# A change to a kernel

A Trainium2 kernel in raw Bass. Each change is traced through the code before it is run; then its result is given, and at the end why.

## The kernel

This version passes the check below. Parts that the changes do not touch are left out, as marked.

~~~python
from contextlib import ExitStack
import concourse.bass as bass
from concourse import mybir
F32 = mybir.dt.float32
F16 = mybir.dt.float16
BF16 = mybir.dt.bfloat16
I32 = mybir.dt.int32
U32 = mybir.dt.uint32
ALU = mybir.AluOpType
ACT = mybir.ActivationFunctionType
AX = mybir.AxisListType
P = 128
LN_EPS = 1e-5
W_SCALE = 64.0
H = 16
LIST_TILE = 256
LIST_PAD = LIST_TILE
class Chain:
    def __init__(self, eng, sem, base=0):
        self.eng, self.sem, self.base, self.n = eng, sem, base, 0
    def __call__(self, ins):
        self.n += 1
        ins.then_inc(self.sem, 1)
        self.eng.wait_ge(self.sem, self.base + self.n)
def settle(eng, passed):
    eng.sem_inc(passed, 1)
def wait(eng, sem, value):
    if not isinstance(value, int) or value > 0:
        eng.wait_ge(sem, value)
def build(nc, x, ctx_in, tau, fside, Wq, bq, Wk, bk, Wv, bv, Wo, bo, gate_w, fc_w, proj_w, out):
    B, S, D = x.shape
    KV = ctx_in.shape[1]
    E, _, F = fc_w.shape
    DK = D // H
    N = B * S
    T = 4
    BLK = T * P
    NBLK = N // BLK
    HALVES = S // BLK
    KD = D // P
    NG = H // 4
    U = NG * T
    CAP = N + LIST_PAD
    NT = (2 * N + E * (LIST_TILE - 1)) // LIST_TILE
    DUMMY = E * CAP
    ROW = D + 2
    SUB = LIST_TILE // P
    NP = F // (2 * P)
    WE = 2 * KD * F
    MAXT = N // LIST_TILE
    CH = 512
    assert (KD, DK, SUB, F // P, NBLK) == (2, 16, 2, 8, B * HALVES) and 2 * E * 4 * CH == NBLK * U * CH
    assert E * KD * F * 2 == NBLK * U * CH
    lists = nc.dram_tensor("lists", (E * CAP + LIST_TILE, ROW), F32, kind="Internal").ap()
    with ExitStack() as es:
        def sb(name, shape, dt=F32):
            return es.enter_context(nc.sbuf_tensor(name, shape, dt))
        def sem(name):
            return es.enter_context(nc.semaphore(name))
        ps = es.enter_context(nc.psum_tensor("ps", [P, 8, 512], F32))
        SCORE, PROBT, OUTB, SUMB, ODD = [0, 1], [4, 5], 6, 7, [2, 3]
        HID, YB, XB = [0, 1, 2, 3], [4, 5], [6, 7]
        ident = sb("ident", [P, P])
        tri = sb("tri", [P, P], BF16)
        ones_bf = sb("ones_bf", [P, P], BF16)
        head_mask = sb("head_mask", [P, 2, 4])
        iota_e = sb("iota_e", [P, E])
        pad_rows = sb("pad_rows", [P, SUB, ROW])
        fcw = sb("fcw", [P, E * WE], F16)
        prw = sb("prw", [P, E * WE], F16)
        gate = sb("gate", [P, KD, E])
        wqT = sb("wqT", [P, KD, D])
        woT = sb("woT", [P, KD, D])
        bq_sb = sb("bq_sb", [P, KD])
        bk_sb = sb("bk_sb", [P, KD])
        bo_sb = sb("bo_sb", [P, D])
        tau4 = sb("tau4", [P, B])
        w_stage = sb("w_stage", [P, 2, CH])
        kT = sb("kT", [P, KD, B, KV])
        v = sb("v", [KV, B, D])
        kbd = sb("kbd", [P, KD, 2, 4, KV])
        vpad = sb("vpad", [KV, H, 2 * DK])
        ones_pad = sb("ones_pad", [KV, 2, 2 * DK])
        dparts = sb("dparts", [3, B, KV], BF16)
        tau_cur = sb("tau_cur", [P, 1])
        bq_cur = sb("bq_cur", [P, KD])
        x_in = sb("x_in", [P, T, D])
        x1 = sb("x1", [P, T, D])
        xnT = sb("xnT", [P, 2, KD, BLK])
        qT = sb("qT", [P, KD, BLK])
# ... lines 91 to 93 left out
        arena = sb("arena", [P, 4096])
        rows = sb("rows", [P, T, 2, ROW])
        stats = sb("stats", [P, T, 6])
        mv = sb("mv", [P, T, 2])
# ... lines 98 to 100 left out
        which = sb("which", [P, 2, T])
        chosen = sb("chosen", [P, 2, T, E])
        chosen_bf = sb("chosen_bf", [P, T, E], BF16)
        place_t = sb("place_t", [P, T, E])
        place = sb("place", [P, E])
        list_base = sb("list_base", [1, E])
        pos = sb("pos", [P, 2, T], I32)
        tw = sb("tw", [P, 4, T])
        row_no = sb("row_no", [P, T])
        tab_j = sb("tab_j", [1, E, MAXT])
        tab_t = sb("tab_t", [1, NT, E])
        tile_row = sb("tile_row", [1, NT], I32)
        tile_w = sb("tile_w", [1, NT], I32)
        pad_at = sb("pad_at", [1, E], I32)
        y_row = sb("y_row", [P, 2, SUB], I32)
        y_scale = sb("y_scale", [P, 2, SUB])
        w_nat = arena[:, 0:2048].rearrange("p (w m d) -> p w m d", w=4, m=KD)
        wkvT = arena[:, 2048:3072].rearrange("p (w k d) -> p w k d", w=2, k=KD)
        ctx_nat = arena[0:KV, 3072:3584].rearrange("p (b d) -> p b d", b=B)
        ctxT = arena[:, 3584:3584 + KD * B * KV].rearrange("p (k n) -> p k n", k=KD)
        bv_sb = attnT[0:KV, 0, 0:D]
        d_row = attnT[0:1, 1, 0:B * KV]
        d_rest = qT[0:1, :, 0:B * KV]
        d_bf = qT[0:1, 0, 256:512].bitcast(BF16)
        d_bf3 = xnT[0:1, 0, 0, 0:256].bitcast(BF16)[:, 0:3 * B * KV]
        probsT = arena[0:KV, :].rearrange("p (s j n) -> p s j n", s=2, j=4)
        h16 = arena[:, 0:2048].bitcast(F16).rearrange("p (s c n) -> p s c n", s=4, c=2)
        h32 = arena[:, 2048:3072].rearrange("p (s n) -> p s n", s=2)
        xT16 = arena[:, 3072:4096].bitcast(F16).rearrange("p (s c n) -> p s c n", s=2, c=2)
        x_list = rows[:, 0:2, :, :]
        tab_w = xnT[0:1, 0, :, :].rearrange("p k n -> p (k n)")[:, 0:3 * NT * E].rearrange("p (w t e) -> p w t e", w=3, e=E)
        tab_r = qT[0:1, 0, 0:2 * NT].rearrange("p (r t) -> p r t", r=2)
        tab_s = qT[0:1, 0, 64:64 + 6 * E].rearrange("p (s e) -> p s e", e=E)
        tab_jw = qT[0:1, 0, 128:128 + E * MAXT].rearrange("p (e j) -> p e j", e=E)
        y = x_in[:, :, :].rearrange("p (s h) d -> p s h d", s=2)
        ctx_loaded, w_loaded, b_loaded, f_loaded = sem("ctx_loaded"), sem("w_loaded"), sem("b_loaded"), sem("f_loaded")
        x_loaded = sem("x_loaded")
        stage_loaded = [sem("stage_loaded0"), sem("stage_loaded1")]
        out_stored = sem("out_stored")
        consts_ready = sem("consts_ready")
        setup_pe, setup_act, setup_dve = sem("setup_pe"), sem("setup_act"), sem("setup_dve")
        d_split, d_moved = sem("d_split"), sem("d_moved")
        keys_ready, values_ready, x_bias_added = sem("keys_ready"), sem("values_ready"), sem("x_bias_added")
        pool_chain, dve_setup, dve_tab = sem("pool_chain"), sem("dve_setup"), sem("dve_tab")
        dve_chain = [sem(f"dve_chain{i}") for i in range(3)]
        hid_high, pool_passed, dve_passed, sp_passed = sem("hid_high"), sem("pool_passed"), sem("dve_passed"), sem("sp_passed")
        xn_ready, tau_ready, res_loaded = sem("xn_ready"), sem("tau_ready"), sem("res_loaded")
        xT_made, xT_copied, q_made, q_ready = sem("xT_made"), sem("xT_copied"), sem("q_made"), sem("q_ready")
        scores_made, shifted, probs_ready = sem("scores_made"), sem("shifted"), sem("probs_ready")
        pT_made, pT_copied, pv_made, attn_ready = sem("pT_made"), sem("pT_copied"), sem("pv_made"), sem("attn_ready")
        o_made, x1_ready = sem("o_made"), sem("x1_ready")
        rows_ready, rows_copied, logits_made = sem("rows_ready"), sem("rows_copied"), sem("logits_made")
        gap_ready, exp_ready, chosen_ready, ranks_made = sem("gap_ready"), sem("exp_ready"), sem("chosen_ready"), sem("ranks_made")
        pos_ready, scattered, rows_free = sem("pos_ready"), sem("scattered"), sem("rows_free")
        w_high, w_rest = sem("w_high"), sem("w_rest")
        tables_ready, pads_written = sem("tables_ready"), sem("pads_written")
        list_loaded = [sem("list_loaded0"), sem("list_loaded1")]
        lx_made, lx_high, lx_rest = sem("lx_made"), sem("lx_high"), sem("lx_rest")
        hid_made, gelu_ready, hid_split, y_made, y_ready = (
            sem("hid_made"), sem("gelu_ready"), sem("hid_split"), sem("y_made"), sem("y_ready"))
        y_added, taken, adds_before = sem("y_added"), sem("taken"), sem("adds_before")
        def chunks_at(u):
            first = u - 3 + sum(d < u for d in (4, 8, 12))
            return [] if u < 3 else [first, first + 1] if u in (4, 8, 12) else [first]
        def stage_dram(e, g, t):
            if g % 2 == 0:
                k, half = divmod(t, 2)
                return fc_w[bass.ds(e, 1), k * P:(k + 1) * P, half * CH:(half + 1) * CH].rearrange("e p n -> p (e n)")
            return proj_w[bass.ds(e, 1), 2 * t * P:(2 * t + 2) * P, :].rearrange("e (h p) n -> p (e h) n", p=P)
        def stage_sb(u, g):
            s = w_stage[:, u % 2, :]
            return s if g % 2 == 0 else s.rearrange("p (h n) -> p h n", h=2)
        def split_dst(e, g, t, part):
            if g % 2 == 0:
                k, half = divmod(t, 2)
                return fcw[:, bass.ds(e * WE + (2 * k + part) * F + half * CH, CH)]
            w = prw[:, :].rearrange("p (f c n) -> p f c n", c=2, n=D)
            return w[:, bass.ds(e * (F // P) + 2 * t, 2), part, :]
        block = es.enter_context(nc.Block())
        @block.sync
        def _(sp):
# ... lines 182 to 184 left out
            sp.dma_start(d_row, fside.rearrange("(a b) k -> a (b k)", a=1)).then_inc(f_loaded, 16)
            sp.dma_start(bk_sb[:], bk.rearrange("(m p) -> p m", p=P), allow_slow_non_contiguous=True).then_inc(b_loaded, 16)
            sp.dma_start(bq_sb[:], bq.rearrange("(m p) -> p m", p=P), allow_slow_non_contiguous=True).then_inc(b_loaded, 16)
            sp.dma_start(bv_sb, bv.rearrange("(a d) -> a d", a=1).to_broadcast([KV, D])).then_inc(b_loaded, 16)
            sp.dma_start(bo_sb[:], bo.rearrange("(a d) -> a d", a=1).to_broadcast([P, D])).then_inc(b_loaded, 16)
            sp.dma_start(tau4[:], tau.rearrange("(a b) -> a b", a=1).to_broadcast([P, B])).then_inc(b_loaded, 16)
            sp.dma_start(gate[:], gate_w.rearrange("(k p) e -> p k e", p=P)).then_inc(b_loaded, 16)
            x_blk0 = x.rearrange("b s d -> (b s) d")[0:BLK, :].rearrange("(t p) d -> p t d", p=P)
            sp.dma_start(x_in[:], x_blk0).then_inc(x_loaded, 16)
            sp.wait_ge(consts_ready, 1)
            sp.dma_start(out[N:N + LIST_PAD, :].rearrange("(h p) d -> p h d", p=P), pad_rows[:, :, 0:D]).then_inc(out_stored, 16)
            sp.dma_start(lists[DUMMY:DUMMY + LIST_TILE, :].rearrange("(h p) r -> p h r", p=P), pad_rows[:]).then_inc(pads_written, 16)
            x_rows = x.rearrange("b s d -> (b s) d")
            def load_block(dst, k, loaded):
                sp.dma_start(dst[:], x_rows[bass.ds(k * BLK, BLK), :].rearrange("(t p) d -> p t d", p=P)).then_inc(loaded, 16)
            def store_x1(k):
                sp.wait_ge(x1_ready, k + 1)
                sp.dma_start(out[bass.ds(k * BLK, BLK), :].rearrange("(t p) d -> p t d", p=P), x1[:]).then_inc(out_stored, 16)
            def body(k, post=True, pre=True):
                if pre:
                    sp.wait_ge(q_made, KD * k + 1)
                    load_block(x_in, k + 1, x_loaded)
                for c in range(U):
                    g, t = divmod(c, T)
                    wait(sp, w_rest, U * k + c - 1)
                    sp.dma_start(stage_sb(c, g), stage_dram(2 * k + g // 2, g, t)).then_inc(stage_loaded[c % 2], 16)
                    if post and c == 0:
                        sp.wait_ge(q_made, KD * (k + 1))
                        settle(sp, sp_passed)
                        sp.wait_ge(out_stored, 16 * k)
                        load_block(x1, k - 1, res_loaded)
                    if post and c == 8:
                        store_x1(k - 1)
            body(0, post=False)
            with sp.Fori(1, NBLK - 1) as k:
                body(k)
            body(NBLK - 1, pre=False)
            sp.wait_ge(rows_ready, NBLK - 1)
            sp.wait_ge(out_stored, 16 * NBLK)
            load_block(x1, NBLK - 1, res_loaded)
            store_x1(NBLK - 1)
            sp.wait_ge(tables_ready, 1)
            for e in range(E):
                at = sp.value_load(pad_at[0:1, e:e + 1], min_val=e * CAP, max_val=e * CAP + N)
                sp.dma_start(lists[bass.ds(at, LIST_PAD), :].rearrange("(h p) r -> p h r", p=P), pad_rows[:]).then_inc(pads_written, 16)
            sp.wait_ge(pads_written, 16 * (E + 1))
            sp.wait_ge(scattered, 16 * 2 * T * NBLK)
            def load_tile(t, slot):
                at = sp.value_load(tile_row[0:1, bass.ds(t, 1)], min_val=0, max_val=DUMMY)
                sp.dma_start(x_list[:, slot], lists[bass.ds(at, LIST_TILE), :].rearrange("(h p) r -> p h r", p=P)).then_inc(list_loaded[slot], 16)
            load_tile(0, 0)
            load_tile(1, 1)
            with sp.Fori(0, (NT - 2) // 2) as i:
                for s in range(2):
                    sp.wait_ge(lx_made, 2 * i + s + 1)
                    sp.wait_ge(taken, 2 * i + s + 1)
                    load_tile(2 * i + s + 2, s)
            for t in range(2 + (NT - 2) // 2 * 2, NT):
                sp.wait_ge(lx_made, t - 1)
                sp.wait_ge(taken, t - 1)
                load_tile(t, t % 2)
            sp.wait_ge(out_stored, 16 * (NBLK + 1))
            sp.wait_ge(y_added, 16 * SUB * NT)
        @block.gpsimd
        def _(pool):
            link = Chain(pool, pool_chain)
            link(pool.memset(pad_rows[:], 0.0))
            link(pool.iota(pad_rows[:, :, D + 1:D + 2].bitcast(I32), pattern=[[P, SUB], [0, 1]], base=N, channel_multiplier=1))
            link(pool.memset(ident[:], 0.0))
            link(pool.affine_select(out=ident[:], in_=ident[:], compare_op=ALU.not_equal, fill=1.0, base=0,
                                    pattern=[[-1, P]], channel_multiplier=1))
            pool.sem_inc(consts_ready, 1)
            link(pool.memset(ones_bf[:], 1.0))
            link(pool.memset(tri[:], 1.0))
            link(pool.affine_select(out=tri[:], in_=tri[:], compare_op=ALU.is_gt, fill=0.0, base=0,
                                    pattern=[[1, P]], channel_multiplier=-1))
            link(pool.memset(head_mask[:], 1.0))
            link(pool.affine_select(out=head_mask[:], in_=head_mask[:], compare_op=ALU.is_ge, fill=0.0, base=0,
                                    pattern=[[-DK, 2], [-2 * DK, 4]], channel_multiplier=1))
            link(pool.affine_select(out=head_mask[:], in_=head_mask[:], compare_op=ALU.is_ge, fill=0.0, base=DK - 1,
                                    pattern=[[DK, 2], [2 * DK, 4]], channel_multiplier=-1))
            for dst, base_step in ((iota_e, 1), (place, CAP), (list_base, CAP)):
                link(pool.iota(dst[:], pattern=[[base_step, E]], base=0, channel_multiplier=0, allow_small_or_imprecise_dtypes=True))
            link(pool.iota(row_no[:], pattern=[[P, T]], base=0, channel_multiplier=1, allow_small_or_imprecise_dtypes=True))
            link(pool.iota(tab_j[:], pattern=[[0, E], [LIST_TILE, MAXT]], base=0, channel_multiplier=0, allow_small_or_imprecise_dtypes=True))
            link(pool.iota(tab_t[:], pattern=[[1, NT], [0, E]], base=0, channel_multiplier=0, allow_small_or_imprecise_dtypes=True))
            link(pool.memset(ones_pad[:], 0.0))
            link(pool.memset(vpad[:], 0.0))
            for par in range(2):
                link(pool.memset(ones_pad[:, par, par * DK:(par + 1) * DK], 1.0))
            pool.sem_inc(consts_ready, 1)
            def batch_keys(b, m):
                wait(pool, scores_made, U * HALVES * b - (0 if m or not b else U // 2))
                pool.tensor_tensor(kbd[:, m].rearrange("p a j k -> p (a j) k"),
                                   kT[:, m, b:b + 1, :].to_broadcast([P, 8, KV]),
                                   head_mask[:].rearrange("p a (j o) -> p (a j) o", o=1).to_broadcast([P, 8, KV]), ALU.mult).then_inc(keys_ready, 1)
            def batch_values(b):
                wait(pool, pv_made, NG * HALVES * b)
                for par in range(2):
                    last = pool.tensor_copy(vpad[:, par::2, par * DK:(par + 1) * DK],
                                            v[:, b, :].rearrange("p (h d) -> p h d", h=H)[:, par::2, :])
                last.then_inc(values_ready, 1)
            def weight_rest(k, c):
                g, t = divmod(c, T)
                pool.wait_ge(w_high, U * k + c + 1)
                pool.tensor_tensor(split_dst(2 * k + g // 2, g, t, 1), stage_sb(c, g), split_dst(2 * k + g // 2, g, t, 0), ALU.subtract).then_inc(w_rest, 1)
            def residual_bias(k):
                pool.wait_ge(res_loaded, 16 * (k + 1))
                pool.tensor_tensor(x1[:], x1[:], bo_sb[:].rearrange("p (o d) -> p o d", o=1).to_broadcast([P, T, D]), ALU.add).then_inc(x_bias_added, 1)
            def scatter(k):
                pool.wait_ge(rows_copied, k + 1)
                pool.wait_ge(pos_ready, k + 1)
                settle(pool, pool_passed)
                for s in range(2):
                    for t in range(T):
                        pool.indirect_dma_start(lists[:, :], bass.IndirectOffsetOnAxis(ap=pos[:, s, t:t + 1], axis=0),
                                                rows[:, t, s, :], None).then_inc(scattered, 16)
            def free_rows(k):
                pool.wait_ge(scattered, 16 * 2 * T * (k + 1))
                pool.sem_inc(rows_free, 1)
            pool.wait_ge(setup_act, 7)
            pool.wait_ge(setup_dve, 2)
            pool.sem_inc(rows_free, 1)
            for m in range(KD):
                batch_keys(0, m)
            batch_values(0)
            for k in range(NBLK):
                if k >= 2:
                    scatter(k - 2)
                if k and k % HALVES == 0:
                    batch_keys(k // HALVES, 1)
                    batch_values(k // HALVES)
                for c in range(U):
                    weight_rest(k, c)
                    if c == 2 and k >= 1:
                        residual_bias(k - 1)
                    if c == 4 and k >= 2:
                        free_rows(k - 2)
                    if c == 6 and (k + 1) % HALVES == 0 and k + 1 < NBLK:
                        batch_keys((k + 1) // HALVES, 0)
            scatter(NBLK - 2)
            residual_bias(NBLK - 1)
            free_rows(NBLK - 2)
            scatter(NBLK - 1)
            pool.wait_ge(out_stored, 16 * (NBLK + 1))
            def add_tile(t, s, first=False):
                if not first:
                    pool.wait_ge(y_added, 16 * SUB * t)
                pool.sem_inc(adds_before, 1)
                pool.wait_ge(y_ready, t + 1)
                settle(pool, pool_passed)
                for h in range(SUB):
                    pool.indirect_dma_start(out[:, :], bass.IndirectOffsetOnAxis(ap=y_row[:, s, h:h + 1], axis=0),
                                            y[:, s, h, :], None, compute_op=ALU.add).then_inc(y_added, 16)
            add_tile(0, 0, first=True)
            with pool.Fori(0, (NT - 1) // 2) as i:
                for s2 in range(2):
                    add_tile(2 * i + s2 + 1, (s2 + 1) % 2)
            pool.wait_ge(y_added, 16 * SUB * NT)
        @block.tensor
        def _(pe):
# ... lines 346 to 369 left out
            def transposed(src, n):
                for c in range(KD):
                    for t in range(T):
                        last = pe.transpose(ps[:, ODD[c], t * P:(t + 1) * P], src[:, t, c * P:(c + 1) * P], ident[:])
                    last.then_inc(xT_made, 1)
            def first_rows(k, n):
                pe.wait_ge(xn_ready, k + 1)
                transposed(x_in, n)
            def project_queries(m, n):
                pe.wait_ge(xT_copied, KD * n)
                for c in range(KD):
                    last = pe.matmul(ps[:, ODD[m], :], wqT[:, c, m * P:(m + 1) * P], xnT[:, 0, c, :], start=(c == 0), stop=(c == KD - 1))
                last.then_inc(q_made, 1)
            def scores(k, u):
                g, t = divmod(u, T)
                m, par = divmod(g, 2)
                if u % (U // 2) == 0:
                    pe.wait_ge(q_ready, KD * k + m + 1)
                    pe.wait_ge(keys_ready, KD * (k // HALVES) + m + 1)
                wait(pe, shifted, U * k + u - 1)
                o = ps[:, SCORE[u % 2], 0:4 * KV]
                pe.matmul(o, qT[:, m, t * P:(t + 1) * P], kbd[:, m, par].rearrange("p j k -> p (j k)"), start=True, stop=False)
                pe.matmul(o, ones_bf[0:3, :], dparts[:, bass.ds(k // HALVES, 1), :].to_broadcast([3, 4, KV]), start=False, stop=True).then_inc(scores_made, 1)
            def transpose_probs(k, u):
                pe.wait_ge(probs_ready, U * k + u + 1)
                wait(pe, pT_copied, U * k + u - 1)
                for j in range(4):
                    last = pe.transpose(ps[0:KV, PROBT[u % 2], j * P:(j + 1) * P], probs[:, u % 4, j, :], ident[:])
                last.then_inc(pT_made, 1)
            def weigh_values(k, g, parts=(0, 1)):
                m, par = divmod(g, 2)
                if 0 in parts:
                    pe.wait_ge(pT_copied, U * k + T * (g + 1))
                    if g == 0:
                        pe.wait_ge(values_ready, k // HALVES + 1)
                    if par == 0:
                        wait(pe, attn_ready, T * (KD * k + m))
                for part in parts:
                    for j in range(4):
# ... lines 409 to 413 left out
            def project_outputs(k, t):
                pe.wait_ge(attn_ready, T * (KD * k + 1) + t + 1)
                for m in range(KD):
                    last = pe.matmul(ps[:, ODD[t // 2], (t % 2) * D:(t % 2 + 1) * D], attnT[:, m, t * P:(t + 1) * P], woT[:, m, :],
                                     start=(m == 0), stop=(m == KD - 1))
                if t % 2:
                    last.then_inc(o_made, 1)
            def second_rows(k, n):
                pe.wait_ge(rows_ready, k + 1)
                transposed(rows[:, :, 0, :], n)
            def logits(n):
                pe.wait_ge(xT_copied, KD * n)
                for t in range(T):
                    for c in range(KD):
                        last = pe.matmul(ps[:, ODD[0], t * E:(t + 1) * E], xnT[:, 1, c, t * P:(t + 1) * P], gate[:, c, :], start=(c == 0), stop=(c == KD - 1))
                last.then_inc(logits_made, 1)
            def ranks(k):
                pe.wait_ge(chosen_ready, k + 1)
                pe.matmul(ps[:, ODD[0], 0:T * E], tri[:], chosen_bf[:].rearrange("p t e -> p (t e)"), start=True, stop=False, skip_group_check=True)
                for t in range(T - 1):
                    later = T - 1 - t
                    pe.matmul(ps[:, ODD[0], (t + 1) * E:T * E].rearrange("p (t e) -> p t e", e=E), ones_bf[:],
                              chosen_bf[:, t:t + 1, :].to_broadcast([P, later, E]), start=False, stop=(t == T - 2), skip_group_check=True)
                for t in range(T):
                    last = pe.matmul(ps[:, ODD[0], T * E:(T + 1) * E], ones_bf[:], chosen_bf[:, t, :], start=(t == 0), stop=(t == T - 1),
                                     skip_group_check=True)
                last.then_inc(ranks_made, 1)
            def body(k, post=True, pre=True):
                n_first, n_second = (2 * k + 1 if post else 2), (2 * k + 2 if pre else 2 * k + 1)
                if not post:
# ... lines 444 to 502 left out
            pe.wait_ge(tables_ready, 1)
            pe.wait_ge(w_high, NBLK * U)
            pe.wait_ge(w_rest, NBLK * U)
            def list_rows(t, s, n):
                pe.wait_ge(list_loaded[s], 16 * n)
                for k in range(KD):
                    for h in range(SUB):
                        last = pe.transpose(ps[:, XB[s], (k * SUB + h) * P:(k * SUB + h + 1) * P], x_list[:, s, h, k * P:(k + 1) * P], ident[:])
                last.then_inc(lx_made, 1)
            def hidden(t, s, step, w):
                if step == 0:
                    pe.wait_ge(lx_rest, t + 1)
                for f2 in range(2):
                    f = 2 * step + f2
                    o = ps[:, HID[step], f2 * LIST_TILE:(f2 + 1) * LIST_TILE]
                    n = 0
                    for k in range(KD):
                        for wp, xp in ((0, 0), (0, 1), (1, 0)):
                            last = pe.matmul(o, fcw[:, bass.ds(w + ((2 * k + wp) * F + f * P), P)],
                                             xT16[:, s, xp, k * LIST_TILE:(k + 1) * LIST_TILE], start=(n == 0), stop=(n == 3 * KD - 1))
                            n += 1
                last.then_inc(hid_made, 1)
            def outputs(t, s, step, w):
                pe.wait_ge(hid_split, NP * t + step + 1)
                for f2 in range(2):
                    for wp, hp in ((0, 0), (0, 1), (1, 0)):
                        for h in range(SUB):
                            first = (step, f2, wp, hp, h) == (0, 0, 0, 0, 0)
                            final = (step, f2, wp) == (NP - 1, 1, 1)
                            last = pe.matmul(ps[:, YB[s], h * D:(h + 1) * D],
                                             h16[:, step, hp, f2 * LIST_TILE + h * P:f2 * LIST_TILE + (h + 1) * P],
                                             prw[:, bass.ds(w + (2 * (2 * step + f2) + wp) * D, D)],
                                             start=first, stop=final, skip_group_check=True)
                if step == NP - 1:
                    last.then_inc(y_made, 1)
            def weights_of(t):
                return pe.value_load(tile_w[0:1, bass.ds(t, 1)], min_val=0, max_val=(E - 1) * WE)
            LAG = 2
            def tile(t, s, w_last, more=True):
                w = weights_of(t)
                for step in range(NP):
                    hidden(t, s, step, w)
                    if step == 1 and more:
                        list_rows(t + 1, 1 - s, (t + 3) // 2)
                    if step >= LAG:
                        outputs(t, s, step - LAG, w)
                    elif w_last is not None:
                        outputs(t - 1, 1 - s, NP - LAG + step, w_last)
            list_rows(0, 0, 1)
            tile(0, 0, None)
            with pe.Fori(0, (NT - 3) // 2) as i:
                for s2 in range(2):
                    tile(2 * i + (s2 + 1), 1 - s2, weights_of(2 * i + s2))
            for t in range(NT - 2, NT):
                tile(t, t % 2, weights_of(t - 1), more=t < NT - 1)
            w = weights_of(NT - 1)
            for step in range(NP - LAG, NP):
                outputs(NT - 1, (NT - 1) % 2, step, w)
        @block.scalar
        def _(act):
# ... lines 563 to 568 left out
            for m in range(KD):
                act.wait_ge(setup_pe, 6 + m)
                act.activation(kT[:, m].rearrange("p b k -> p (b k)"), ps[:, 5 + m, 0:B * KV], ACT.Identity, bias=bk_sb[:, m:m + 1]).then_inc(setup_act, 1)
            for i in range(3):
                act.wait_ge(d_split, 1)
                act.dma_start(dparts[i:i + 1, :, :].rearrange("p b k -> p (b k)"), d_bf3[:, i * B * KV:(i + 1) * B * KV]).then_inc(d_moved, 16)
            def copy_rows(n, second):
                for c in range(KD):
                    act.wait_ge(xT_made, KD * (n - 1) + c + 1)
                    act.copy(xnT[:, second, c, :], ps[:, ODD[c], :]).then_inc(xT_copied, 1)
            def copy_queries(k, m):
                if m == 0:
                    act.wait_ge(tau_ready, k + 1)
                act.wait_ge(q_made, KD * k + m + 1)
                act.activation(qT[:, m, :], ps[:, ODD[m], :], ACT.Identity, bias=bq_cur[:, m:m + 1], scale=tau_cur[:, 0:1]).then_inc(q_ready, 1)
            def exponentials(k, u):
                act.wait_ge(shifted, U * k + u + 1)
                act.activation(probs[:, u % 4], probs[:, u % 4], ACT.Exp).then_inc(probs_ready, 1)
            def copy_probs(k, u):
                act.wait_ge(pT_made, U * k + u + 1)
                g, t = divmod(u, T)
                if t == 0:
                    wait(act, pv_made, NG * k + g - 1)
                act.copy(probsT[:, g % 2, :, t * P:(t + 1) * P], ps[0:KV, PROBT[u % 2], :].rearrange("p (j n) -> p j n", j=4)).then_inc(pT_copied, 1)
            def weight_high(k, c):
                g, t = divmod(c, T)
                act.wait_ge(stage_loaded[c % 2], 16 * (U // 2 * k + c // 2 + 1))
                act.activation(split_dst(2 * k + g // 2, g, t, 0), stage_sb(c, g), ACT.Copy, scale=W_SCALE)
                act.activation(w_stage[:, c % 2, :], w_stage[:, c % 2, :], ACT.Copy, scale=W_SCALE).then_inc(w_high, 1)
            def both_rows(k):
                act.wait_ge(rows_ready, k + 1)
                act.copy(rows[:, :, 1, 0:D], rows[:, :, 0, 0:D]).then_inc(rows_copied, 1)
            def gap_exponential(k):
                act.wait_ge(gap_ready, k + 1)
                act.activation(tw[:, 1, :], tw[:, 0, :], ACT.Exp).then_inc(exp_ready, 1)
            def body(k, post=True, pre=True):
                n_first, n_second = (2 * k + 1 if post else 2), (2 * k + 2 if pre else 2 * k + 1)
                for u in range(U):
# ... lines 607 to 638 left out
            def row_high(t, s):
                act.wait_ge(lx_made, t + 1)
                act.copy(xT16[:, s, 0, :], ps[:, XB[s], :]).then_inc(lx_high, 1)
            def gelu(t, step, first=False):
                act.wait_ge(hid_made, NP * t + step + 1)
                if not (first and step < 2):
                    act.wait_ge(hid_split, NP * t + step - 1)
                act.activation(h32[:, step % 2, :], ps[:, HID[step], :], ACT.Gelu, scale=1.0 / W_SCALE).then_inc(gelu_ready, 1)
            def tile(t, s, first=False, more=True):
                for step in range(NP):
                    gelu(t, step, first)
                    if step == 1 and more:
                        row_high(t + 1, 1 - s)
            row_high(0, 0)
            tile(0, 0, first=True)
            with act.Fori(0, (NT - 3) // 2) as i:
                for s2 in range(2):
                    tile(2 * i + (s2 + 1), 1 - s2)
            for t in range(NT - 2, NT):
                tile(t, t % 2, more=t < NT - 1)
        @block.vector
        def _(dve):
# ... lines 661 to 673 left out
            DVE_CHAIN = 66
            def rows_norm(src, dst):
                def statistics(ts=range(T)):
                    for t in ts:
                        last = dve.bn_stats(stats[:, t, :], src[:, t, :])
                    link(last)
                    if T - 1 in ts:
                        settle(dve, dve_passed)
                        for t in range(T):
                            last = dve.bn_aggr(mv[:, t, :], stats[:, t, :])
                        link(last)
                def rstd():
                    var, half_bits, r, a, b = (ln[:, i, :] for i in range(5))
                    link(dve.tensor_scalar(var, mv[:, :, 1], LN_EPS, None, ALU.add))
                    link(dve.tensor_scalar(half_bits.bitcast(I32), var.bitcast(I32), 1, None, ALU.logical_shift_right))
                    link(dve.tensor_scalar(r.bitcast(I32), half_bits.bitcast(I32), -1.0, float(0x5F3759DF), ALU.mult, ALU.add))
                    for _ in range(3):
                        link(dve.scalar_tensor_tensor(out=a, in0=var, scalar=-0.5, in1=r, op0=ALU.mult, op1=ALU.mult))
                        link(dve.tensor_tensor(b, a, r, ALU.mult))
                        link(dve.scalar_tensor_tensor(out=r, in0=b, scalar=1.5, in1=r, op0=ALU.add, op1=ALU.mult))
                def scale(ready):
                    for t in range(T):
                        last = dve.tensor_scalar(dst(t), src[:, t, :], mv[:, t, 0:1], ln[:, 2, t:t + 1], ALU.subtract, ALU.mult)
                    last.then_inc(ready, 1)
                return statistics, rstd, scale
            statistics1, rstd1, scale1 = rows_norm(x_in, lambda t: x_in[:, t, :])
            statistics2, rstd2, scale2 = rows_norm(x1, lambda t: rows[:, t, 0, 0:D])
            def tau_of(k):
                wait(dve, q_ready, KD * k)
                link(dve.tensor_scalar(tau_cur[:], tau4[:, bass.ds(k // HALVES, 1)], 0.25, None, ALU.mult))
                dve.tensor_scalar(bq_cur[:], bq_sb[:], tau_cur[:, 0:1], None, ALU.mult).then_inc(tau_ready, 1)
            def shifted_scores(k, u):
                s = ps[:, SCORE[u % 2], 0:4 * KV].rearrange("p (j k) -> p j k", j=4)
                dve.wait_ge(scores_made, U * k + u + 1)
                link(dve.tensor_reduce(nmax[:, u % 2, :], s, AX.X, ALU.max, negate=True))
                wait(dve, pT_made, U * k + u - 3)
                dve.tensor_tensor(probs[:, u % 4], s, nmax[:, u % 2, :].rearrange("p (j o) -> p j o", o=1).to_broadcast([P, 4, KV]), ALU.add).then_inc(shifted, 1)
            def divide(k, m, t):
                dve.wait_ge(pv_made, NG * k + 2 * m + 2)
                n = slice(t * P, (t + 1) * P)
                link(dve.reciprocal(attnT[:, m, n], ps[:, SUMB, n]))
                dve.tensor_tensor(attnT[:, m, n], ps[:, OUTB, n], attnT[:, m, n], ALU.mult).then_inc(attn_ready, 1)
            def residual(k, i):
                if i == 0:
                    dve.wait_ge(x_bias_added, k + 1)
                dve.wait_ge(o_made, 2 * k + i + 1)
                ts = range(2 * i, 2 * i + 2)
                link(dve.tensor_tensor(x1[:, 2 * i:2 * i + 2, :], ps[:, ODD[i], :].rearrange("p (t d) -> p t d", t=2), x1[:, 2 * i:2 * i + 2, :], ALU.add))
                if i == 1:
                    dve.sem_inc(x1_ready, 1)
                    settle(dve, dve_passed)
                statistics2(ts)
# ... lines 726 to 743 left out
            def row_notes(k):
                dve.wait_ge(exp_ready, k + 1)
                link(dve.tensor_scalar(tw[:, 2, :], tw[:, 1, :], 1.0, None, ALU.add))
                link(dve.reciprocal(tw[:, 3, :], tw[:, 2, :]))
                dve.tensor_copy(rows[:, :, 0, D], tw[:, 3, :])
                dve.tensor_tensor(rows[:, :, 1, D], tw[:, 1, :], tw[:, 3, :], ALU.mult)
                for s in range(2):
                    last = dve.tensor_copy(rows[:, :, s, D + 1].bitcast(I32), row_no[:])
                link(last)
                dve.tensor_scalar(row_no[:], row_no[:], float(BLK), None, ALU.add)
            def places(k):
                dve.wait_ge(ranks_made, k + 1)
                link(dve.tensor_tensor(place_t[:], ps[:, ODD[0], 0:T * E].rearrange("p (t e) -> p t e", t=T),
                                       place[:].rearrange("p (o e) -> p o e", o=1).to_broadcast([P, T, E]), ALU.add))
                dve.tensor_tensor(place[:], ps[:, ODD[0], T * E:(T + 1) * E], place[:], ALU.add)
                for s in range(2):
                    last = dve.tensor_tensor(chosen[:, s], chosen[:, s], place_t[:], ALU.mult)
                link(last)
                for s in range(2):
                    last = dve.tensor_reduce(which[:, s, :], chosen[:, s], AX.X, ALU.add)
                link(last)
                dve.tensor_copy(pos[:], which[:]).then_inc(pos_ready, 1)
            def scale_rows(k):
                dve.wait_ge(rows_free, k + 1)
                scale2(rows_ready)
            def body(k, post=True, pre=True):
                after = {u: [] for u in range(U)}
                if pre:
# ... lines 772 to 817 left out
            link(dve.tensor_tensor(length, place[0:1, :], list_base[:], ALU.subtract))
            link(dve.tensor_tensor(tab_jw[:], length.rearrange("p (e o) -> p e o", o=1).to_broadcast([1, E, MAXT]), tab_j[:], ALU.is_gt))
            link(dve.tensor_reduce(tiles, tab_jw[:], AX.X, ALU.add))
            link(dve.tensor_tensor_scan(end, one, tiles, 0.0, ALU.mult, ALU.add))
            link(dve.tensor_tensor(begin, end, tiles, ALU.subtract))
            link(dve.tensor_scalar(shift, begin, -float(LIST_TILE), -float(DUMMY), ALU.mult, ALU.add))
            link(dve.tensor_tensor(shift, shift, list_base[:], ALU.add))
            def over_tiles(row):
                return row.rearrange("p (o e) -> p o e", o=1).to_broadcast([1, NT, E])
            dve.tensor_tensor(tab_w[:, 0], over_tiles(begin), tab_t[:], ALU.is_le)
            link(dve.tensor_tensor(tab_w[:, 1], over_tiles(end), tab_t[:], ALU.is_le))
            dve.tensor_reduce(tab_r[:, 0, :], tab_w[:, 1], AX.X, ALU.add)
            dve.tensor_tensor(tab_w[:, 0], tab_w[:, 0], tab_w[:, 1], ALU.subtract)
            link(dve.scalar_tensor_tensor(out=tab_w[:, 2], in0=tab_t[:], scalar=float(LIST_TILE), in1=over_tiles(shift), op0=ALU.mult, op1=ALU.add))
            link(dve.tensor_tensor(tab_w[:, 2], tab_w[:, 2], tab_w[:, 0], ALU.mult))
            link(dve.tensor_reduce(tab_r[:, 1, :], tab_w[:, 2], AX.X, ALU.add))
            dve.tensor_scalar(tile_row[:], tab_r[:, 1, :], float(DUMMY), None, ALU.add)
            link(dve.tensor_scalar(tile_w[:], tab_r[:, 0, :], float(E - 1), float(WE), ALU.min, ALU.mult))
            dve.sem_inc(tables_ready, 1)
            def row_rest(t, s):
                dve.wait_ge(lx_high, t + 1)
                dve.tensor_tensor(xT16[:, s, 1, :], ps[:, XB[s], :], xT16[:, s, 0, :], ALU.subtract).then_inc(lx_rest, 1)
            def take_weights(t, s, n, first=False):
                dve.wait_ge(list_loaded[s], 16 * n)
                if not first:
                    dve.wait_ge(adds_before, t)
                dve.tensor_copy(y_row[:, s, :], x_list[:, s, :, D + 1].bitcast(I32))
                dve.tensor_scalar(y_scale[:, s, :], x_list[:, s, :, D], 1.0 / W_SCALE, None, ALU.mult).then_inc(taken, 1)
            def split_hidden(t, step):
                dve.wait_ge(gelu_ready, NP * t + step + 1)
                dve.tensor_copy(h16[:, step, 0, :], h32[:, step % 2, :]).then_inc(hid_high, 1)
                dve.wait_ge(hid_high, NP * t + step + 1)
                dve.tensor_tensor(h16[:, step, 1, :], h32[:, step % 2, :], h16[:, step, 0, :], ALU.subtract).then_inc(hid_split, 1)
            def results(t, s):
                dve.wait_ge(y_made, t + 1)
                for h in range(SUB):
                    last = dve.tensor_scalar(y[:, s, h, :], ps[:, YB[s], h * D:(h + 1) * D], y_scale[:, s, h:h + 1], None, ALU.mult)
                last.then_inc(y_ready, 1)
            def tile(t, s, first=False, more=True):
                for step in range(NP):
                    split_hidden(t, step)
                    if step == 1:
                        take_weights(t, s, (t + 2) // 2, first)
                        if more:
                            row_rest(t + 1, 1 - s)
                        if not first:
                            results(t - 1, 1 - s)
# ... lines 865 to 872 left out
_INS = ['x', 'ctx_1024', 'condB_tau', 'fside_BxS2_0', 'L0_xcond_Wq', 'L0_xcond_bq', 'L0_xcond_Wk', 'L0_xcond_bk',
        'L0_xcond_Wv', 'L0_xcond_bv', 'L0_xcond_Wo', 'L0_xcond_bo', 'L0_ffn_gate_w', 'L0_ffn_fc_w', 'L0_ffn_proj_w']
def kernel(**inputs):
# ... lines 876 to 881 left out
    for name in _INS:
        a = _np.ascontiguousarray(inputs[name])
        arrays[f"in_{name}"] = a
        args.append(nc.dram_tensor(f"in_{name}", a.shape, _mybir.dt.from_np(a.dtype), kind="ExternalInput").ap())
    b, s, d = arrays["in_x"].shape
    args.append(nc.dram_tensor("out", (b * s + LIST_PAD, d), F32, kind="ExternalOutput").ap())
# ... lines 888 to 891 left out
~~~

## The check

Each version is built for the chip and then run in the instruction-level simulator with its race detector on. The run must end, and the outputs must be finite and agree with the reference within bounds. A version can fail by a data race, a semaphore race, a deadlock, NaN or inf, wrong values, a read of memory that it has not written, or a refusal by the build. The simulator fills memory that was never written with NaN and refuses most reads of bytes that still belong to an earlier tile.

## Change 1, to the kernel above

~~~diff
--- before.py
+++ after.py
@@ -48,6 +48,7 @@
     NP = F // (2 * P)
     WE = 2 * KD * F
     MAXT = N // LIST_TILE
+    STAGES = 4
     CH = 512
     assert (KD, DK, SUB, F // P, NBLK) == (2, 16, 2, 8, B * HALVES) and 2 * E * 4 * CH == NBLK * U * CH
     assert E * KD * F * 2 == NBLK * U * CH
@@ -65,7 +66,6 @@
         ones_bf = sb("ones_bf", [P, P], BF16)
         head_mask = sb("head_mask", [P, 2, 4])
         iota_e = sb("iota_e", [P, E])
-        pad_rows = sb("pad_rows", [P, SUB, ROW])
         fcw = sb("fcw", [P, E * WE], F16)
         prw = sb("prw", [P, E * WE], F16)
         gate = sb("gate", [P, KD, E])
@@ -75,7 +75,7 @@
         bk_sb = sb("bk_sb", [P, KD])
         bo_sb = sb("bo_sb", [P, D])
         tau4 = sb("tau4", [P, B])
-        w_stage = sb("w_stage", [P, 2, CH])
+        w_stage = sb("w_stage", [P, STAGES, CH])
         kT = sb("kT", [P, KD, B, KV])
         v = sb("v", [KV, B, D])
         kbd = sb("kbd", [P, KD, 2, 4, KV])
@@ -107,8 +107,6 @@
         pos = sb("pos", [P, 2, T], I32)
         tw = sb("tw", [P, 4, T])
         row_no = sb("row_no", [P, T])
-        tab_j = sb("tab_j", [1, E, MAXT])
-        tab_t = sb("tab_t", [1, NT, E])
         tile_row = sb("tile_row", [1, NT], I32)
         tile_w = sb("tile_w", [1, NT], I32)
         pad_at = sb("pad_at", [1, E], I32)
@@ -128,6 +126,10 @@
         h32 = arena[:, 2048:3072].rearrange("p (s n) -> p s n", s=2)
         xT16 = arena[:, 3072:4096].bitcast(F16).rearrange("p (s c n) -> p s c n", s=2, c=2)
         x_list = rows[:, 0:2, :, :]
+        pad_rows = x1[:, :, :].rearrange("p t d -> p (t d)")[:, 0:SUB * ROW].rearrange("p (h r) -> p h r", h=SUB)
+        tab_c = kT[0:1, :, :, :].rearrange("p m b k -> p (m b k)")
+        tab_t = tab_c[:, 0:NT * E].rearrange("p (t e) -> p t e", e=E)
+        tab_j = tab_c[:, NT * E:(NT + MAXT) * E].rearrange("p (e j) -> p e j", e=E)
         tab_w = xnT[0:1, 0, :, :].rearrange("p k n -> p (k n)")[:, 0:3 * NT * E].rearrange("p (w t e) -> p w t e", w=3, e=E)
         tab_r = qT[0:1, 0, 0:2 * NT].rearrange("p (r t) -> p r t", r=2)
         tab_s = qT[0:1, 0, 64:64 + 6 * E].rearrange("p (s e) -> p s e", e=E)
@@ -135,7 +137,7 @@
         y = x_in[:, :, :].rearrange("p (s h) d -> p s h d", s=2)
         ctx_loaded, w_loaded, b_loaded, f_loaded = sem("ctx_loaded"), sem("w_loaded"), sem("b_loaded"), sem("f_loaded")
         x_loaded = sem("x_loaded")
-        stage_loaded = [sem("stage_loaded0"), sem("stage_loaded1")]
+        stage_loaded = [sem(f"stage_loaded{i}") for i in range(STAGES)]
         out_stored = sem("out_stored")
         consts_ready = sem("consts_ready")
         setup_pe, setup_act, setup_dve = sem("setup_pe"), sem("setup_act"), sem("setup_dve")
@@ -154,6 +156,7 @@
         pos_ready, scattered, rows_free = sem("pos_ready"), sem("scattered"), sem("rows_free")
         w_high, w_rest = sem("w_high"), sem("w_rest")
         tables_ready, pads_written = sem("tables_ready"), sem("pads_written")
+        pads_made = sem("pads_made")
         list_loaded = [sem("list_loaded0"), sem("list_loaded1")]
         lx_made, lx_high, lx_rest = sem("lx_made"), sem("lx_high"), sem("lx_rest")
         hid_made, gelu_ready, hid_split, y_made, y_ready = (
@@ -168,7 +171,7 @@
                 return fc_w[bass.ds(e, 1), k * P:(k + 1) * P, half * CH:(half + 1) * CH].rearrange("e p n -> p (e n)")
             return proj_w[bass.ds(e, 1), 2 * t * P:(2 * t + 2) * P, :].rearrange("e (h p) n -> p (e h) n", p=P)
         def stage_sb(u, g):
-            s = w_stage[:, u % 2, :]
+            s = w_stage[:, u % STAGES, :]
             return s if g % 2 == 0 else s.rearrange("p (h n) -> p h n", h=2)
         def split_dst(e, g, t, part):
             if g % 2 == 0:
@@ -194,6 +197,7 @@
             sp.wait_ge(consts_ready, 1)
             sp.dma_start(out[N:N + LIST_PAD, :].rearrange("(h p) d -> p h d", p=P), pad_rows[:, :, 0:D]).then_inc(out_stored, 16)
             sp.dma_start(lists[DUMMY:DUMMY + LIST_TILE, :].rearrange("(h p) r -> p h r", p=P), pad_rows[:]).then_inc(pads_written, 16)
+            sp.wait_ge(pads_written, 16)
             x_rows = x.rearrange("b s d -> (b s) d")
             def load_block(dst, k, loaded):
                 sp.dma_start(dst[:], x_rows[bass.ds(k * BLK, BLK), :].rearrange("(t p) d -> p t d", p=P)).then_inc(loaded, 16)
@@ -206,8 +210,8 @@
                     load_block(x_in, k + 1, x_loaded)
                 for c in range(U):
                     g, t = divmod(c, T)
-                    wait(sp, w_rest, U * k + c - 1)
-                    sp.dma_start(stage_sb(c, g), stage_dram(2 * k + g // 2, g, t)).then_inc(stage_loaded[c % 2], 16)
+                    wait(sp, w_rest, U * k + c + 1 - STAGES)
+                    sp.dma_start(stage_sb(c, g), stage_dram(2 * k + g // 2, g, t)).then_inc(stage_loaded[c % STAGES], 16)
                     if post and c == 0:
                         sp.wait_ge(q_made, KD * (k + 1))
                         settle(sp, sp_passed)
@@ -224,6 +228,7 @@
             load_block(x1, NBLK - 1, res_loaded)
             store_x1(NBLK - 1)
             sp.wait_ge(tables_ready, 1)
+            sp.wait_ge(pads_made, 1)
             for e in range(E):
                 at = sp.value_load(pad_at[0:1, e:e + 1], min_val=e * CAP, max_val=e * CAP + N)
                 sp.dma_start(lists[bass.ds(at, LIST_PAD), :].rearrange("(h p) r -> p h r", p=P), pad_rows[:]).then_inc(pads_written, 16)
@@ -248,8 +253,10 @@
         @block.gpsimd
         def _(pool):
             link = Chain(pool, pool_chain)
-            link(pool.memset(pad_rows[:], 0.0))
-            link(pool.iota(pad_rows[:, :, D + 1:D + 2].bitcast(I32), pattern=[[P, SUB], [0, 1]], base=N, channel_multiplier=1))
+            def make_pads():
+                link(pool.memset(pad_rows[:], 0.0))
+                link(pool.iota(pad_rows[:, :, D + 1:D + 2].bitcast(I32), pattern=[[P, SUB], [0, 1]], base=N, channel_multiplier=1))
+            make_pads()
             link(pool.memset(ident[:], 0.0))
             link(pool.affine_select(out=ident[:], in_=ident[:], compare_op=ALU.not_equal, fill=1.0, base=0,
                                     pattern=[[-1, P]], channel_multiplier=1))
@@ -266,8 +273,6 @@
             for dst, base_step in ((iota_e, 1), (place, CAP), (list_base, CAP)):
                 link(pool.iota(dst[:], pattern=[[base_step, E]], base=0, channel_multiplier=0, allow_small_or_imprecise_dtypes=True))
             link(pool.iota(row_no[:], pattern=[[P, T]], base=0, channel_multiplier=1, allow_small_or_imprecise_dtypes=True))
-            link(pool.iota(tab_j[:], pattern=[[0, E], [LIST_TILE, MAXT]], base=0, channel_multiplier=0, allow_small_or_imprecise_dtypes=True))
-            link(pool.iota(tab_t[:], pattern=[[1, NT], [0, E]], base=0, channel_multiplier=0, allow_small_or_imprecise_dtypes=True))
             link(pool.memset(ones_pad[:], 0.0))
             link(pool.memset(vpad[:], 0.0))
             for par in range(2):
@@ -314,6 +319,10 @@
                 if k and k % HALVES == 0:
                     batch_keys(k // HALVES, 1)
                     batch_values(k // HALVES)
+                    if k // HALVES == B - 1:
+                        pool.wait_ge(keys_ready, KD * B)
+                        link(pool.iota(tab_j[:], pattern=[[0, E], [LIST_TILE, MAXT]], base=0, channel_multiplier=0, allow_small_or_imprecise_dtypes=True))
+                        link(pool.iota(tab_t[:], pattern=[[1, NT], [0, E]], base=0, channel_multiplier=0, allow_small_or_imprecise_dtypes=True))
                 for c in range(U):
                     weight_rest(k, c)
                     if c == 2 and k >= 1:
@@ -325,8 +334,10 @@
             scatter(NBLK - 2)
             residual_bias(NBLK - 1)
             free_rows(NBLK - 2)
+            pool.wait_ge(out_stored, 16 * (NBLK + 1))
+            make_pads()
+            pool.sem_inc(pads_made, 1)
             scatter(NBLK - 1)
-            pool.wait_ge(out_stored, 16 * (NBLK + 1))
             def add_tile(t, s, first=False):
                 if not first:
                     pool.wait_ge(y_added, 16 * SUB * t)
@@ -592,9 +603,9 @@
                 act.copy(probsT[:, g % 2, :, t * P:(t + 1) * P], ps[0:KV, PROBT[u % 2], :].rearrange("p (j n) -> p j n", j=4)).then_inc(pT_copied, 1)
             def weight_high(k, c):
                 g, t = divmod(c, T)
-                act.wait_ge(stage_loaded[c % 2], 16 * (U // 2 * k + c // 2 + 1))
+                act.wait_ge(stage_loaded[c % STAGES], 16 * (U // STAGES * k + c // STAGES + 1))
                 act.activation(split_dst(2 * k + g // 2, g, t, 0), stage_sb(c, g), ACT.Copy, scale=W_SCALE)
-                act.activation(w_stage[:, c % 2, :], w_stage[:, c % 2, :], ACT.Copy, scale=W_SCALE).then_inc(w_high, 1)
+                act.activation(w_stage[:, c % STAGES, :], w_stage[:, c % STAGES, :], ACT.Copy, scale=W_SCALE).then_inc(w_high, 1)
             def both_rows(k):
                 act.wait_ge(rows_ready, k + 1)
                 act.copy(rows[:, :, 1, 0:D], rows[:, :, 0, 0:D]).then_inc(rows_copied, 1)
~~~

### Trace

1. The hunks in order.
- `STAGES = 4` is a new constant.
- The separate `pad_rows` is removed.
- `w_stage` goes from 2 to 4 slots of `CH`.
- The separate `tab_j` and `tab_t` are removed.
- `pad_rows` becomes a view of the first `SUB * ROW` floats of `x1`; `tab_t` and `tab_j` become views of partition 0 of `kT`.
- `stage_loaded` becomes four semaphores, and `pads_made` is new.
- `stage_sb` indexes `u % STAGES`.
- SP gains `sp.wait_ge(pads_written, 16)` after the first pad stores, a stage wait of `c + 1 - STAGES`, and a wait on `pads_made`.
- Pool wraps the pad writes in `make_pads`, moves the two table iotas to the last batch's start, and calls `make_pads()` again before `scatter(NBLK - 1)`, behind the moved `out_stored` wait.
- `weight_high` uses the four slots.

2. Stage ring. U = NG * T = 16, so a block holds four trips round four slots. For block 0, chunks 0 to 2 have no positive wait; chunk 3 waits for 0 and is skipped; chunk 4 waits `w_rest` >= 1, which is chunk 0, the previous holder of slot 0. At k = 1, c = 0 the wait is 13, so chunk 12 of block 0 (slot 0) is finished. At c = 15 it is 16k + 12, so chunk 11 of that block is finished. Each slot is free when reloaded.

3. Stage arrival. `16 * (U // STAGES * k + c // STAGES + 1)` gives 16 for (0,0), 32 for (0,4), 80 for (1,0), and each semaphore gains 64 a block. A slot's next load is issued only after `w_rest` for its last load, which follows ACT's wait through `w_high`. Thus only one load per semaphore is in flight, and the Trainium skill's DMA page warning about two DMAs sharing one semaphore does not apply. The in-place activation and Pool's subtraction both use the same slot `c % 4`. This closes.

4. Does the weaker `w_rest` wait remove an order that the x1 load needed? At c = 0 the x1 load also has `sp.wait_ge(q_made, KD * (k + 1))` and `sp.wait_ge(out_stored, 16 * k)`. The place of the last query projection relative to `second_rows` is inside `body` on the tensor queue, which is left out. The explicit `q_made` wait looks like the guard, but this point stays undecided and carries little weight.

5. Space, since the total is large. The assert gives E = 2 * NBLK; the sizes are not shown, so E = 8, B = 2, KV = 64 is tried. `fcw` and `prw` take 131072 bytes; `arena` 16384; `rows` 8256; `xnT` 8192; `w_stage` 8192; `x_in`, `x1`, `qT` and (in left-out lines, sizes inferred) `attnT`, `probs` 20480; `wqT` and `woT` 4096; `kbd` 4096; `vpad` 2048; `v` 2048; `kT` 1024; `bo_sb` 1024; `ident`, `tri`, `ones_bf` 1024; the rest about 1900. The sum is about 209836 of about 212800 bytes. The change's own growth is 4096 - 2064 - 992 = 1040 bytes. It fits under those sizes.

6. Table views. With the same sizes N = 2048, NT = (4096 + 2040) // 256 = 23, MAXT = 8, so the tables need (23 + 8) * 8 = 248 floats, against KD * B * KV = 256 in `kT`. They fit. The last reads of `kT` are `batch_keys(B-1, 0)` in the preceding block and `batch_keys(B-1, 1)` just above the iotas. `pool.wait_ge(keys_ready, KD * B)` waits for both to complete, which the GPSIMD page requires because Pool order alone does not bind its cores.

7. Are the tables written before DVE reads `tab_j` and `tab_t`? The iotas are linked, so Pool waits for them. Later Pool runs `free_rows(NBLK - 2)`, which brings `rows_free` to 1 + (NBLK - 1) = NBLK. `scale_rows(NBLK - 1)` on DVE waits for exactly that, and the tables are built from the final `place`, after the last block. The order holds. The ACT writes of `kT` are before `pool.wait_ge(setup_act, 7)`.

8. First life of the pads. SUB * ROW = 516 floats, and `x1` has 1024, so the view lies in rows t = 0, t = 1 and four floats of t = 2. Pool links memset and iota, then raises `consts_ready`; SP waits for it before both pad stores. The first x1 load is in body(1): `lists` has been stored by the new `pads_written` wait, and `out` by `out_stored` >= 16. No x1 load can overtake the pad reads.

9. Second life. Pool now runs
`residual_bias(NBLK - 1)`, `free_rows(NBLK - 2)`, `pool.wait_ge(out_stored, 16 * (NBLK + 1))`, `make_pads()`.
The memset overwrites `x1`, which holds block NBLK - 1. The question is whether every reader of that block is done.
The count is one pad store plus NBLK stores of `x1`, so the wait does cover the last `store_x1`. That store starts on `sp.wait_ge(x1_ready, k + 1)`.

10. Who else reads the last `x1`? In `residual(k, 1)` DVE does the linked add, then `dve.sem_inc(x1_ready, 1)`, and only after it `statistics2(ts)`, whose `bn_stats` reads `x1`. Then come the `rstd` chain and `scale2`, built as `rows_norm(x1, ...)`, which reads `src[:, t, :]` of `x1` for t = 0 to 3 into `rows`. So `x1_ready` says that the add is finished, and nothing about the normalisation.

11. Does another Pool wait cover it? `residual_bias(NBLK - 1)` waits on `res_loaded`, before the DVE add. `free_rows(NBLK - 2)` waits on `scattered` of the previous block. Worse, its `rows_free` increment is the one that lets `scale2` start for NBLK - 1, since `scale_rows` waits for NBLK. The first wait on Pool that implies `rows_ready` for the last block is `pool.wait_ge(rows_copied, k + 1)` in `scatter(NBLK - 1)`, which comes after `make_pads()`. `pos_ready` also stands there.
SP does not help: its `rows_ready` wait is for NBLK - 1, one block less.

12. So DVE's reads of `x1[:, 0:2, :]` and part of row 2 by `scale2`, and Pool's memset of the same bytes, are left unordered. The normalisation is several dependent DVE instructions; the store takes at least the roughly 2 µs fixed DMA cost on the DMA page, so a real overlap is possible. If the memset came first, the last block would be normalised from zeros.

13. Remaining: `pads_made` is raised after the linked iota, and SP waits for it before the E pad stores; this is ordered. The moved `out_stored` wait cannot deadlock, because what the last store needs of Pool comes from `residual_bias` and earlier work, which Pool has already issued. The scatter-add still follows `out_stored`.

14. The finding is the reuse of `x1` for the second pads without a wait for the last `scale2`. The order is absent on every schedule, so the race detector should report it whatever values result. Wrong values would be a consequence, not the first failure. The ring, the table views and the first pads close; step 4 is a minor unknown. The forecast is a data race on `x1`.

Verdict before the run: it fails with a data race (chance of passing: 6 in 100).

### Result

The version failed with a data race.

~~~text
RaceCondition: Single-core race (core 0)
WRITE(x1) without proper synchronization with prior op READ(x1) which is DVE instruction #468, but this WRITE is only synchronized with DVE instructions through #467.
Prior Instruction I-5307 : DVE BNStats out=[dt.float32@stats_set+12:[[24, 128], [1, 6]]] in=[dt.float32@x1_set+512:[[1024, 128], [1, 256]]] 
Current Instruction I-793 :  PL Memset wait:S[out_stored]>=80 out=[dt.float32@x1_set:[[1024, 128], [1, 516]]] mode=Const constant=0  update:S[pool_chain]++1
~~~

## Trying a fix

Steps 10 to 12 found it. The Pool `Memset` waits only for `out_stored` >= 80, which orders it after DVE #467, likely the residual add. DVE #468 is `bn_stats` of row t = 2 (`x1_set+512`), whose first four floats the 516-float memset covers; `scale2` is equally exposed.

~~~diff
--- before.py
+++ after.py
@@ -336,4 +336,5 @@
             free_rows(NBLK - 2)
             pool.wait_ge(out_stored, 16 * (NBLK + 1))
+            pool.wait_ge(rows_ready, NBLK)
             make_pads()
             pool.sem_inc(pads_made, 1)
~~~

`rows_ready` reaches NBLK on the last `scale2` instruction of the last block, so every DVE read of `x1` precedes the memset. No cycle is apparent: `scale_rows(NBLK - 1)` needs `rows_free` at NBLK, which `free_rows(NBLK - 2)` gives before the new wait. No space is added. The remaining risk is a second fault that this race hid, in the `kT` tables, the stage ring or left-out lines; the printed orders there look closed. Chance of passing: 90 in 100.

The patched version passed the check.

The run confirms that waiting for the last `rows_ready` closes the race and that no second fault was hidden in the simulator; the patched version was not run on a chip. The patch cures the fault and keeps the whole change. It gives up only the unsafe overlap of `make_pads()` with the last block's normalisation. The try's "likely the residual add" for DVE #467 rests on printed lines: the linked add stands just before `x1_ready` and `statistics2(ts)`.

## Why change 1 failed

A completed store shows that the store's own read is done and that what its start waited for had happened, not that every reader of the buffer has finished. The rule comes from the code: SP starts the last store on `x1_ready`, which DVE raises between the add and the normalisation. In the kernel before the change `pad_rows` was a separate tensor, written once, so no reader of `x1` could meet it.

On a chip (not run) the engines meet only through semaphores, as the Trainium skill's overview states. BNStats would likely finish inside the store's time, but `scale2` comes after the whole `rstd` chain and could read pad values in rows 0 and 1 and four floats of row 2.

The trace in hindsight. Steps 10 and 11 decided it. Step 12 stressed `scale2`; the message reports the earlier BNStats, which step 10 names.

Step 12 is false in "the last block would be normalised from zeros": the memset covers 516 of each partition's 1024 floats, so row 3 and most of row 2 stay, and the iota then writes two of the covered words.

Step 6 is false in saying that the GPSIMD page requires the `keys_ready` wait. Both operands start at partition 0, so core 0 handles the shared bytes in both instructions, while the page warns of a read of what a different core wrote.

The counts in steps 2, 3, 7 and 9 recount correctly. NBLK = 4, from the 80 in the message, confirms E = 8 in step 5; B and KV stay guesses, so the total in step 5 and the 256 floats of `kT` in step 6 rest on them; the 248 floats of the tables do not. Step 4 rested on left-out lines; the pass of the patched version settles the space, and for the simulator only its order and the table views.

To carry over. When a scratch view is laid over a buffer that already has other uses, list every reader of its last contents and check that the new writer is ordered after each of them, not merely after the store.
